# A change to a kernel

A Trainium2 kernel in Tile for eight cores. Each change is traced through the code before it is run; then its result is given, and at the end why.

## The inputs

From the reference program:

~~~python
kernel_name = 'mk_recurrent_d1_jaxref_r4_e9a0b2'
~~~

The reference program's inputs, by name, type and shape, before any split over the cores:

~~~text
L0_attn_x: bfloat16 [4, 1024, 256]
L0_attn_W_in: bfloat16 [8, 1024, 256]
L0_attn_conv_w: bfloat16 [8, 512, 4]
L0_attn_conv_b: bfloat16 [8, 512]
L0_attn_W_x: bfloat16 [8, 48, 512]
L0_attn_W_dt: bfloat16 [8, 512, 16]
L0_attn_b_dt: bfloat16 [8, 512]
L0_attn_A_log: bfloat16 [8, 512, 16]
L0_attn_D_par: bfloat16 [8, 512]
L0_attn_W_out: bfloat16 [8, 256, 512]
L0_ffn_Wr: bfloat16 [256, 8]
L0_ffn_W1: bfloat16 [8, 256, 1024]
L0_ffn_b1: bfloat16 [8, 1024]
L0_ffn_W2: bfloat16 [8, 1024, 256]
L0_ffn_b2: bfloat16 [8, 256]
~~~

## The kernel

This version passes the check below.

~~~python
from collections import deque
from contextlib import ExitStack
from concourse import mybir, bass
from concourse.libnrt import get_dma_mask_from_physical, logical_to_physical_core_id, PhysicalAddress
from concourse.masks import make_identity
BF = mybir.dt.bfloat16
F = mybir.dt.float32
ACT = mybir.ActivationFunctionType
OP = mybir.AluOpType
POOL = mybir.EngineType.Pool
DEPTH, T, TC, NCH = 8, 1024, 512, 2
NS = 16
FMAX = 3.4028234663852886e38
LIM = 1048576.0
XLIM = 1e24
MANUAL = {mybir.EngineType.Activation, mybir.EngineType.PE}
def input_shard_spec():
    row = ("core_a", "core_b")
    return {
        "L0_attn_x": (row, None, None),
        "L0_attn_conv_w": (None, "hbm", None),
        "L0_attn_conv_b": (None, "hbm"),
        "L0_attn_W_dt": (None, "hbm", None),
        "L0_attn_b_dt": (None, "hbm"),
        "L0_attn_A_log": (None, "hbm", None),
        "L0_attn_D_par": (None, "hbm"),
    }
def kernel(tc, ins, outs):
    nc = tc.nc
    V, S, G, PE, SY = nc.vector, nc.scalar, nc.gpsimd, nc.tensor, nc.sync
    I = {k[3:]: v for k, v in ins.items()}
    I = {k.replace("attn_", "").replace("ffn_", ""): v for k, v in I.items()}
    out = outs[0]
    hs = SY.partition_id() % 2
    hv = V.partition_id() % 2
    with ExitStack() as st:
        cst = st.enter_context(tc.sbuf_pool(name="cst", bufs=1))
        dram = st.enter_context(tc.tile_pool(name="dr", bufs=1, space=bass.MemoryType.DRAM))
        ps = st.enter_context(tc.psum_pool(name="ps", bufs=2))
        psb = st.enter_context(tc.psum_pool(name="psb", bufs=4))
        psy = st.enter_context(tc.psum_pool(name="psy", bufs=1))
        def cl_tile(shape, dt, name):
            return ps.tile(shape, dt, name=name, tag="cl")
        idb = cst.tile([128, 128], BF, name="idb")
        make_identity(nc, idb[:])
        idf = cst.tile([128, 128], F, name="idf")
        make_identity(nc, idf[:])
        onec = cst.tile([128, 1], BF, name="onec")
        V.memset(onec[:], 1.0)
        ones = cst.tile([1, 128], BF, name="ones")
        V.memset(ones[:], 1.0)
        pown = cst.tile([1, NCH, TC], F, name="pown")
        ppar = cst.tile([1, NCH, TC], F, name="ppar")
        x32 = cst.tile([128, 2, T], F, name="x32")
        xb = cst.tile([128, 2, 3 + T], BF, name="xb")
        xto = cst.tile([128, 4, 256], BF, name="xto")
        gate = cst.tile([128, 4, 256], BF, name="gate")
        acc = cst.tile([128, 4, 256], F, name="acc")
        xob = cst.tile([128, 2, 4, 128], BF, name="xob")
        oh = cst.tile([128, 4, 8], F, name="oh")
        b1c = cst.tile([128, 8, 8], F, name="b1c")
        ur = cst.tile([128, NCH, 2, TC], BF, name="ur")
        yr = cst.tile([128, NCH, 2, TC], BF, name="yr")
        dB_d = [dram.tile([128 * 8193], BF, name=f"dB_d{i}") for i in range(2)]
        C_d = [dram.tile([16, TC], BF, name=f"C_d{i}") for i in range(2)]
        every = dram.tile([128, NCH, 8, 512], BF, name="every")
        def full(d, r):
            return d[0:128 * r].rearrange("(k r) -> k r", r=r)
        def diag(d, r):
            return d[:].rearrange("(k r) -> k r", r=r + 1)[:, 0:r].rearrange("k (n m) -> k n m", m=128)[:, :, 0]
        rt = st.enter_context(tc.sbuf_pool(name="rt", bufs=1))
        wt = st.enter_context(tc.sbuf_pool(name="wt", bufs=2))
        w1p = st.enter_context(tc.sbuf_pool(name="w1p", bufs=1))
        cc = st.enter_context(tc.collective(replica_groups=[list(range(8))], shared_outs=[ur[:], yr[:], every[:], ppar[:]], sems=8))
        def exchange(dst, src, sem):
            for arm in tc.SwitchCoreId([POOL], n=128):
                pd = logical_to_physical_core_id(arm.logical ^ 1, 0, trn_type="TRN2")
                mask = get_dma_mask_from_physical(arm.pa.phys, pd)
                pa = PhysicalAddress.from_phys(pd)
                cc.remote_dma(dst, src, remote_sem=sem, pid=pa.pnc, routing_id=pa.rid, dma_engine_mask=mask)
            cc.wait_inc(sem, bin(mask).count("1"), acquire=[dst])
        def prep_load(l):
            wi = w1p.tile([128, 4, 256], BF, name="wi")
            for j in range(2):
                SY.dma_start(wi[:, j, :], I["W_in"][l, bass.ds(hs * 256 + j * 128, 128), :])
                SY.dma_start(wi[:, 2 + j, :], I["W_in"][l, bass.ds(hs * 256 + 512 + j * 128, 128), :])
            cw = w1p.tile([128, 2, 4], BF, name="cw")
            SY.dma_start(cw[:], I["conv_w"][l].rearrange("(b p) r -> p b r", p=128))
            al = w1p.tile([128, 2, 16], BF, name="al")
            SY.dma_start(al[:], I["A_log"][l].rearrange("(b p) r -> p b r", p=128))
            vec = w1p.tile([128, 3, 2], BF, name="vec")
            for j, nm in enumerate(("conv_b", "b_dt", "D_par")):
                SY.dma_start(vec[:, j, :], I[nm][l].rearrange("(b p) -> p b", p=128))
            wd = w1p.tile([128, 2, 16], BF, name="wd")
            SY.dma_start(wd[:], I["W_dt"][l].rearrange("(b p) r -> p b r", p=128))
            wo = w1p.tile([128, 2, 2, 256], BF, name="wo")
            wx = w1p.tile([48, 2, 256], BF, name="wx")
            for s in range(2):
                off = hs * 256 if s == 0 else hs * (-256) + 256
                SY.dma_start(wx[:, s, :], I["W_x"][l, :, bass.ds(off, 256)])
                for db in range(2):
                    SY.dma_start(wo[:, db, s, :], I["W_out"][l, db * 128:(db + 1) * 128, bass.ds(off, 256)])
            return wi, cw, al, vec, wd, wo, wx
        def prep(l, W, loads):
            wi, cw, al, vec, wd, wo, wx = loads
            bias = wt.tile([128, 2, 2], F, name="bias")
            V.tensor_copy(bias[:], vec[:, 0:2, :])
            W["bias"] = bias
            dcw = w1p.tile([128, 8, 128], BF, name="dcw")
            for b in range(2):
                G.tensor_tensor(dcw[:, 4 * b:4 * b + 4], idb[:].unsqueeze(1).to_broadcast([128, 4, 128]), cw[:, b, :].unsqueeze(2).to_broadcast([128, 4, 128]), OP.mult)
            A = wt.tile([128, 2, NS], F, name="A")
            S.activation(A[:], al[:], ACT.Exp)
            V.tensor_scalar(A[:], A[:], -1.0, None, OP.mult)
            W["A"] = A
            dD = wt.tile([128, 2, 128], BF, name="dD")
            G.tensor_tensor(dD[:], idb[:].unsqueeze(1).to_broadcast([128, 2, 128]), vec[:, 2, :].unsqueeze(2).to_broadcast([128, 2, 128]), OP.mult)
            W["dD"] = dD
            yield 1
            wxt = wt.tile([128, 4, 49], BF, name="wxt")
            V.memset(wxt[:, :, 48:49], 1.0)
            p = cl_tile([128, 4, 48], BF, "p_wx")
            for q in range(4):
                PE.transpose(p[:, q, :], wx[:, q // 2, (q % 2) * 128:(q % 2 + 1) * 128], idb[0:48, 0:48])
            S.activation(wxt[:, :, 0:48], p[:], ACT.Copy)
            W["wxt"] = wxt
            yield 1
            wdt = wt.tile([16, 2, 128], BF, name="wdt")
            p = cl_tile([16, 2, 128], BF, "p_wd")
            for cb in range(2):
                PE.transpose(p[:, cb, :], wd[:, cb, :], idb[:])
            S.activation(wdt[:], p[:], ACT.Copy)
            W["wdt"] = wdt
            yield 1
            wz = wt.tile([128, 2, 2, 128], BF, name="wz")
            p = cl_tile([128, 2, 2, 128], BF, "p_wz")
            for db in range(2):
                for cb in range(2):
                    PE.transpose(p[:, db, cb, :], wi[:, 2 + cb, db * 128:(db + 1) * 128], idb[:])
            S.activation(wz[:], p[:], ACT.Copy)
            W["wz"] = wz
            yield 1
            wk = wt.tile([128, 2, 2, 4, 128], BF, name="wk")
            for db in range(2):
                for cb in range(2):
                    p = cl_tile([128, 4, 128], F, "p_wk")
                    for k in range(4):
                        PE.matmul(p[:, k, :], wi[:, cb, db * 128:(db + 1) * 128], dcw[:, cb * 4 + k, :], start=True, stop=True)
                    S.activation(wk[:, db, cb], p[:], ACT.Copy)
                    yield 1
            W["wk"] = wk
            wot = wt.tile([128, 4, 2, 128], BF, name="wot")
            p = cl_tile([128, 4, 2, 128], BF, "p_wo")
            for q in range(4):
                for db in range(2):
                    PE.transpose(p[:, q, db, :], wo[:, db, q // 2, (q % 2) * 128:(q % 2 + 1) * 128], idb[:])
                if q == 1:
                    yield 1
            S.activation(wot[:], p[:], ACT.Copy)
            W["wot"] = wot
            yield 1
        def router():
            xo32 = rt.tile([128, 2, 4, 128], F, name="xo32")
            for db in range(2):
                V.tensor_copy(xo32[:, db].rearrange("p (c b) k -> p c (b k)", b=2), x32[:, db, :].rearrange("p (c h k) -> p c h k", h=2, k=256)[:, :, bass.ds(hv, 1), :].squeeze(2))
            G.tensor_copy(xob[:], xo32[:])
            wr32 = rt.tile([128, 2, 8], F, name="wr32")
            V.tensor_copy(wr32[:], wr[:])
            pl = cl_tile([128, 4, 8], F, "pl")
            for c in range(4):
                for db in range(2):
                    PE.matmul(pl[:, c, :], xo32[:, db, c, :], wr32[:, db, :], start=(db == 0), stop=(db == 1))
            lg = rt.tile([128, 4, 8], F, name="lg")
            V.tensor_copy(lg[:], pl[:])
            mx = rt.tile([128, 4], F, name="mx")
            V.reduce_max(mx[:], lg[:], axis=mybir.AxisListType.X)
            mxb = mx[:].unsqueeze(2).to_broadcast([128, 4, 8])
            yield 1
            sh = rt.tile([128, 4, 8], F, name="sh")
            V.tensor_tensor(sh[:], lg[:], mxb, OP.subtract)
            S.activation(sh[:], sh[:], ACT.Exp)
            sm = rt.tile([128, 4], F, name="sm")
            V.reduce_sum(sm[:], sh[:], axis=mybir.AxisListType.X)
            pm = rt.tile([128, 4], F, name="pm")
            V.reciprocal(pm[:], sm[:])
            rank = rt.tile([128, 4, 8], F, name="rank")
            for e in range(8):
                V.memset(rank[:, :, e], float(8 - e))
            V.tensor_tensor(oh[:], lg[:], mxb, OP.is_ge)
            V.tensor_tensor(oh[:], oh[:], rank[:], OP.mult)
            V.reduce_max(mx[:], oh[:], axis=mybir.AxisListType.X)
            V.tensor_tensor(oh[:], oh[:], mxb, OP.is_equal)
            V.tensor_tensor(oh[:], oh[:], pm[:].unsqueeze(2).to_broadcast([128, 4, 8]), OP.mult)
            yield 1
            pb = cl_tile([128, 8, 8], BF, "pb")
            for fb in range(8):
                PE.transpose(pb[:, fb, :], b1r[:, fb * 128:(fb + 1) * 128], idb[0:8, 0:8])
            V.tensor_copy(b1c[:], pb[:])
            yield 1
        with ExitStack() as s1:
            p1 = s1.enter_context(tc.sbuf_pool(name="p1", bufs=1))
            xt = p1.tile([128, 8, 256], BF, name="xt")
            for q in range(2):
                SY.dma_start(xt[:, 4 * q:4 * q + 4, :], I["x"][0].rearrange("(t p) d -> p t d", p=128)[:, 4 * q:4 * q + 4, :])
            loads0 = prep_load(0)
            wr = rt.tile([128, 2, 8], BF, name="wr")
            SY.dma_start(wr[:], I["Wr"][:, :].rearrange("(b p) e -> p b e", p=128))
            b1r = rt.tile([8, 1024], BF, name="b1r")
            SY.dma_start(b1r[:], I["b1"][:, :])
            z = p1.tile([128, 4096], BF, name="zeros")
            G.memset(z[:], 0.0)
            for d in dB_d:
                for hh in range(2):
                    SY.dma_start(full(d, 8192)[:, hh * 4096:(hh + 1) * 4096], z[:])
            st6 = p1.tile([128, 8, 6], F, name="st6")
            mv = p1.tile([128, 8, 2], F, name="mv")
            for t in range(8):
                V.bn_stats(st6[:, t, :], xt[:, t, :])
                V.bn_aggr(mv[:, t, :], st6[:, t, :])
            rstd = p1.tile([128, 8], F, name="rstd")
            V.tensor_scalar(rstd[:], mv[:, :, 1], 1e-5, None, OP.add)
            S.activation(rstd[:], rstd[:], ACT.Ln)
            S.activation(rstd[:], rstd[:], ACT.Exp, scale=-0.5)
            xn = p1.tile([128, 8, 256], F, name="xn")
            for t in range(8):
                V.tensor_scalar(xn[:, t, :], xt[:, t, :], mv[:, t, 0:1], rstd[:, t:t + 1], OP.subtract, OP.mult)
            V.memset(xb[:, :, 0:3], 0.0)
            for q in range(2):
                for db in range(2):
                    pt = cl_tile([128, 512], F, "pt")
                    for j in range(4):
                        PE.transpose(pt[:, j * 128:(j + 1) * 128], xn[:, 4 * q + j, db * 128:(db + 1) * 128], idf[:])
                    S.activation(xb[:, db, 3 + q * 512:3 + (q + 1) * 512], pt[:], ACT.Copy)
                    V.tensor_copy(x32[:, db, q * 512:(q + 1) * 512], pt[:])
            V.tensor_copy(xto[:].rearrange("p (c b) d -> p c b d", b=2), xt[:].rearrange("p (c h b) d -> p c h b d", h=2, b=2)[:, :, bass.ds(hv, 1), :, :].squeeze(2))
            Ws = {0: {}}
            for _ in prep(0, Ws[0], loads0):
                pass
        apool = st.enter_context(tc.sbuf_pool(name="apool", bufs=7))
        hpool = st.enter_context(tc.sbuf_pool(name="hpool", bufs=5))
        ctp = st.enter_context(tc.sbuf_pool(name="ctp", bufs=5))
        qp = st.enter_context(tc.sbuf_pool(name="qp", bufs=3))
        cl = st.enter_context(tc.sbuf_pool(name="cl", bufs=2))
        c1 = st.enter_context(tc.sbuf_pool(name="c1", bufs=1))
        def pre(l, c, W, R):
            i = l * NCH + c
            t0 = c * TC
            R["W"] = W
            u = cl.tile([128, 2, TC], BF, name="u")
            px = [cl_tile([128, TC], F, f"px{cb}") for cb in range(2)]
            for cb in range(2):
                for k in range(4):
                    for db in range(2):
                        PE.matmul(px[cb][:], W["wk"][:, db, cb, k, :], xb[:, db, t0 + k:t0 + k + TC], start=(k == 0 and db == 0), stop=(k == 3 and db == 1))
                    if k == 1 or (k == 3 and cb == 0):
                        yield 1
            for cb in range(2):
                S.activation(u[:, cb], px[cb][:], ACT.Silu, bias=W["bias"][:, 0, cb:cb + 1])
            V.tensor_scalar(u[:], u[:], LIM, None, OP.min)
            exchange(ur[:, c], u[:], cc.sems[c])
            R["u"] = u
            hold[0] = 1
            yield 1
            zs = cl.tile([128, 2, TC], BF, name="zs")
            pz = [cl_tile([128, TC], F, f"pz{cb}") for cb in range(2)]
            for cb in range(2):
                for db in range(2):
                    PE.matmul(pz[cb][:], W["wz"][:, db, cb, :], xb[:, db, 3 + t0:3 + t0 + TC], start=(db == 0), stop=(db == 1))
                if cb == 0:
                    yield 1
            for cb in range(2):
                S.activation(zs[:, cb], pz[cb][:], ACT.Silu)
            hold[0] = 0
            R["zs"] = zs
            yield 4
            us = [u[:, 0, :], u[:, 1, :], ur[:, c, 0, :], ur[:, c, 1, :]]
            pd = cl_tile([49, TC], F, "pd")
            for q in range(4):
                PE.matmul(pd[:], W["wxt"][:, q, :], us[q], start=(q == 0), stop=(q == 3))
            xd = c1.tile([49, TC], BF, name="xd")
            V.tensor_scalar(xd[:], pd[:], LIM, -LIM, OP.min, OP.max)
            cd, dd = C_d[i % 2], dB_d[i % 2]
            SY.dma_start(cd[:], xd[32:48, :])
            pbt = cl_tile([128, 4, NS], F, "pbt")
            for kb in range(4):
                for q in range(4):
                    PE.matmul(pbt[:, kb, :], us[q][:, kb * 128:(kb + 1) * 128], W["wxt"][:, q, 16:32], start=(q == 0), stop=(q == 3))
                if kb == 1:
                    yield 1
            bt = c1.tile([128, 4, NS], BF, name="bt")
            V.tensor_scalar(bt[:], pbt[:], LIM, -LIM, OP.min, OP.max)
            SY.dma_start(diag(dd, 8192), bt[:].rearrange("p b n -> p (b n)"))
            dB0 = qp.tile([128, 4, 4, 128], BF, name="dB")
            V.tensor_tensor(dB0[:], idb[:].unsqueeze(1).unsqueeze(1).to_broadcast([128, 4, 4, 128]), bt[:, :, 0:4].unsqueeze(3).to_broadcast([128, 4, 4, 128]), OP.mult)
            yield 1
            dl = cl.tile([128, 2, TC], BF, name="dl")
            pdt = [cl_tile([128, TC], F, f"pdt{cb}") for cb in range(2)]
            for cb in range(2):
                PE.matmul(pdt[cb][:], W["wdt"][:, cb, :], xd[0:16, :], start=True, stop=True)
            for cb in range(2):
                S.activation(dl[:, cb], pdt[cb][:], ACT.Softplus, bias=W["bias"][:, 1, cb:cb + 1])
            R["dB"] = [dB0]
            R["cb"] = []
            for q in range(4):
                if q > 0:
                    dB = qp.tile([128, 4, 4, 128], BF, name="dB")
                    SY.dma_start(dB[:], full(dd, 8192).rearrange("p (b n m) -> p b n m", n=16, m=128)[:, :, 4 * q:4 * q + 4, :])
                    R["dB"].append(dB)
                ct = qp.tile([128, 4, TC], BF, name="cbt")
                SY.dma_start(ct[:], cd[4 * q:4 * q + 4, :].unsqueeze(0).to_broadcast([128, 4, TC]))
                R["cb"].append(ct)
            yield 1
            du = c1.tile([128, 2, TC], BF, name="du")
            V.tensor_tensor(du[:], dl[:], u[:], OP.mult)
            R["dl"] = dl
            yield 1
            pT = cl_tile([128, 2, 4, 128], BF, "pT")
            for cb in range(2):
                for kb in range(4):
                    PE.transpose(pT[:, cb, kb, :], du[:, cb, kb * 128:(kb + 1) * 128], idb[:])
            duT = cl.tile([128, 2, 4, 128], BF, name="duT")
            S.activation(duT[:], pT[:], ACT.Copy)
            R["duT"] = duT
            yield 1
            yield 1
            xa = c1.tile([49, TC], BF, name="xa")
            S.activation(xa[:], xd[:], ACT.Abs)
            pm_ = cl_tile([1, TC], F, "pmass")
            for cb in range(2):
                PE.matmul(pm_[:], onec[:], zs[:, cb, :], start=(cb == 0), stop=False)
            PE.matmul(pm_[:], onec[0:49], xa[:], start=False, stop=True)
            if l == 0:
                S.activation(pown[:, c, :], pm_[:], ACT.Copy)
            else:
                ms = c1.tile([1, TC], F, name="ms")
                S.activation(ms[:], pm_[:], ACT.Copy)
                G.tensor_tensor(pown[:, c, :], pown[:, c, :], ms[:], OP.add)
            if l == DEPTH - 1:
                exchange(ppar[:, c], pown[:, c], cc.sems[6 + c])
            yield 1
        def post(l, c, R):
            W, py = R["W"], R["py"]
            t0 = c * TC
            yg = c1.tile([128, 2, TC], BF, name="yg")
            for cb in range(2):
                V.scalar_tensor_tensor(yg[:, cb], R["zs"][:, cb], LIM, py[:, cb], OP.min, OP.mult)
            exchange(yr[:, c], yg[:], cc.sems[2 + c])
            yield 4
            ys = [yg[:, 0, :], yg[:, 1, :], yr[:, c, 0, :], yr[:, c, 1, :]]
            po = [cl_tile([128, TC], F, f"po{db}") for db in range(2)]
            for db in range(2):
                for q in range(4):
                    PE.matmul(po[db][:], W["wot"][:, q, db, :], ys[q], start=(q == 0), stop=(q == 3))
                V.tensor_tensor(x32[:, db, t0:t0 + TC], po[db][:], x32[:, db, t0:t0 + TC], OP.add)
                if l < DEPTH - 1:
                    V.tensor_scalar(xb[:, db, 3 + t0:3 + t0 + TC], x32[:, db, t0:t0 + TC], XLIM, -XLIM, OP.min, OP.max)
                yield 1 if db == 0 else 2
        def moe_load(e):
            w1 = c1.tile([128, 2, 1024], BF, name="w1")
            w2 = c1.tile([128, 8, 256], BF, name="w2")
            b2 = c1.tile([1, 256], BF, name="b2")
            SY.dma_start(w1[:], I["W1"][e].rearrange("(b p) f -> p b f", p=128))
            SY.dma_start(w2[:], I["W2"][e].rearrange("(b p) f -> p b f", p=128))
            SY.dma_start(b2[:], I["b2"][e:e + 1, :])
            return w1, w2, b2
        def moe(e, loads):
            w1, w2, b2 = loads
            h = c1.tile([128, 8, 512], BF, name="h")
            for fb in range(8):
                ph = cl_tile([128, 512], F, "ph")
                for db in range(2):
                    PE.matmul(ph[:], w1[:, db, fb * 128:(fb + 1) * 128], xob[:, db].rearrange("p c k -> p (c k)"), start=(db == 0), stop=(db == 1))
                S.activation(h[:, fb, :], ph[:], ACT.Gelu, bias=b1c[:, fb, e:e + 1])
                hold[0] = 1 if fb < 7 else 0
                yield 1
            for c in range(4):
                po = cl_tile([128, 256], F, "po")
                for fb in range(8):
                    PE.matmul(po[:], h[:, fb, c * 128:(c + 1) * 128], w2[:, fb, :], start=(fb == 0), stop=False)
                    if fb == 3:
                        yield 1
                PE.matmul(po[:], ones[:], b2[:], start=False, stop=True)
                if e == 0:
                    V.tensor_scalar(acc[:, c, :], po[:], oh[:, c, e:e + 1], None, OP.mult)
                else:
                    V.scalar_tensor_tensor(acc[:, c, :], po[:], oh[:, c, e:e + 1], acc[:, c, :], OP.mult, OP.add)
                yield 1
            if e == 7:
                S.activation(gate[:], acc[:], ACT.Silu)
        def final(c):
            t0 = c * TC
            xf = c1.tile([128, 2, 256], F, name="xf")
            V.tensor_copy(xf[:], x32[:, :, t0:t0 + TC].rearrange("p b (h k) -> p b h k", h=2)[:, :, bass.ds(hv, 1), :].squeeze(2))
            init = 0.0 if c == 0 else pown[:, c - 1, TC - 1:TC]
            V.tensor_tensor_scan(pown[:, c, :], pown[:, c, :], ppar[:, c, :], init, OP.max, OP.max)
            ok = c1.tile([1, 256], BF, name="ok")
            V.tensor_scalar(ok[:].unsqueeze(1), pown[:, c, :].rearrange("p (h k) -> p h k", h=2)[:, bass.ds(hv, 1), :], 0.99 * LIM, None, OP.is_lt)
            pk = cl_tile([128, 2], F, "pk")
            for b in range(2):
                PE.matmul(pk[:, b:b + 1], ok[:, b * 128:(b + 1) * 128], onec[0:1], start=True, stop=True)
            keep = c1.tile([128, 2], F, name="keep")
            V.tensor_copy(keep[:], pk[:])
            yield 1
            pf = cl_tile([128, 2, 256], F, "pf")
            for b in range(2):
                for db in range(2):
                    PE.transpose(pf[:, b, db * 128:(db + 1) * 128], xf[:, db, b * 128:(b + 1) * 128], idf[:])
            s = c1.tile([128, 2, 256], F, name="sfin")
            V.tensor_scalar(s[:], pf[:], FMAX, -FMAX, OP.min, OP.max)
            o = c1.tile([128, 512], BF, name="o")
            for b in range(2):
                V.scalar_tensor_tensor(s[:, b], s[:, b], keep[:, b:b + 1], gate[:, 2 * c + b, :], OP.mult, OP.mult)
            V.tensor_tensor(o[:], s[:].rearrange("p b d -> p (b d)"), xto[:, 2 * c:2 * c + 2, :].rearrange("p b d -> p (b d)"), OP.add)
            inc = cc.remote_dma_broadcast_einops(every[:, c], o[:], remote_sem=cc.sems[4 + c], repeat="R p f -> S p R f")
            cc.wait_inc(cc.sems[4 + c], inc, acquire=[every[:, c]])
            for b in range(4):
                for hh in range(2):
                    (SY if hh == 0 else S).dma_start(out[b, t0 + 256 * hh:t0 + 256 * hh + 256, :].rearrange("(b p) d -> p b d", p=128), every[:, c, 2 * b + hh, :].rearrange("p (b d) -> p b d", b=2))
            yield 1
        hold = [0]
        class Side:
            def __init__(self, *gens):
                self.q, self.wait = deque(gens), 0
            def step(self):
                if self.wait > 0:
                    self.wait -= 1
                    return False
                while self.q:
                    d = next(self.q[0], None)
                    if d is None:
                        self.q.popleft()
                        continue
                    self.wait = d - 1
                    return True
                return False
            def drain(self):
                while self.q:
                    self.wait = 0
                    self.step()
        n = DEPTH * NCH
        LA, LAG, LB, NSTEP = 12, 8, 2, 32
        Rs = {0: {}}
        order = [(q, cb, j) for q in range(4) for cb in range(2) for j in range(4)]
        def emit_exp(i, s):
            R = Rs[i]
            q, cb, j = order[s]
            if j % 2 == 0:
                R.setdefault("a", {})[s // 2] = apool.tile([128, 2, TC], F, name="a")
            S.activation(R["a"][s // 2][:, j % 2, :], R["dl"][:, cb, :], ACT.Exp, scale=R["W"]["A"][:, cb, 4 * q + j:4 * q + j + 1])
        def emit_b(i, s):
            R = Rs[i]
            q, cb, j = order[s]
            bp = psb.tile([128, TC], F, name="bp")
            for kb in range(4):
                PE.matmul(bp[:, kb * 128:(kb + 1) * 128], R["duT"][:, cb, kb, :], R["dB"][q][:, kb, j, :], start=True, stop=True)
            R.setdefault("bs", {})[s] = bp
        def emit_y(i, s):
            R = Rs[i]
            q, cb, j = order[s]
            if s == 0:
                R["py"] = psy.tile([128, 2, TC], F, name="py")
            py = R["py"]
            if q == 0 and j == 0:
                PE.matmul(py[:, cb, :], R["W"]["dD"][:, cb, :], R["u"][:, cb, :], start=True, stop=False)
            PE.matmul(py[:, cb, :], idb[:], R["ct"].pop(s), start=False, stop=(q == 3 and j == 3))
        with tc.manual_schedule(engines=MANUAL):
            Side(pre(0, 0, Ws[0], Rs[0])).drain()
            exp_at, y_q = [0, 0], deque()
            hc = ml = None
            b_at = [0, 0]
            moe_at = {2 * e + 1: e for e in range(7)} | {14: 7}
            def advance_exp(i, s, most):
                while most > 0:
                    ei, es = exp_at
                    if ei >= n or ei * NSTEP + es > i * NSTEP + s + LA or ei not in Rs or "dl" not in Rs[ei]:
                        return
                    emit_exp(ei, es)
                    es += 1
                    exp_at[:] = [ei, es] if es < NSTEP else [ei + 1, 0]
                    most -= 1
            def advance_b(i, s):
                while b_at[0] * NSTEP + b_at[1] <= i * NSTEP + s + LB:
                    bi, bs = b_at
                    if bi >= n or bi not in Rs or "duT" not in Rs[bi]:
                        return
                    emit_b(bi, bs)
                    bs += 1
                    b_at[:] = [bi, bs] if bs < NSTEP else [bi + 1, 0]
            for i in range(n):
                l, c = divmod(i, NCH)
                chain, fill = [], []
                if i > 0:
                    def late(i=i):
                        yield LAG + 1
                        while any(a == i - 1 for a, _ in y_q):
                            yield 1
                        yield from post(*divmod(i - 1, NCH), Rs[i - 1])
                    chain.append(late())
                if i == 0:
                    fill.append(router())
                if c == 0 and l + 1 < DEPTH:
                    Ws[l + 1] = {}
                    fill.append(prep(l + 1, Ws[l + 1], prep_load(l + 1)))
                if i + 1 in moe_at:
                    ml = moe_load(moe_at[i + 1])
                if i in moe_at:
                    fill.append(moe(moe_at[i], mloads))
                mloads = ml
                if i + 1 < n:
                    ln, cn = divmod(i + 1, NCH)
                    Rs[i + 1] = {}
                    chain.append(pre(ln, cn, Ws[ln], Rs[i + 1]))
                if i == n - 1:
                    chain.append(final(0))
                chain, fill = Side(*chain), Side(*fill)
                if c == 0 and l + 1 < DEPTH:
                    fill.wait = 3
                new = cl.tile([128, 2, NS], F, name="hc")
                for s in range(NSTEP):
                    q, cb, j = order[s]
                    if not hold[0]:
                        advance_exp(i, s, 3 if s == 0 and i == 0 else 2)
                    while exp_at[0] < i or exp_at[0] == i and exp_at[1] <= s:
                        advance_exp(i, s, 1)
                    if s == NSTEP - 1:
                        chain.drain()
                        fill.drain()
                    R = Rs[i]
                    advance_b(i, s)
                    if j % 2 == 0:
                        H = hpool.tile([128, 2, TC], BF, name="H")
                    init = 0.0 if c == 0 else hc[:, cb, 4 * q + j:4 * q + j + 1]
                    V.tensor_tensor_scan(H[:, j % 2, :], R["a"][s // 2][:, j % 2, :], R["bs"].pop(s)[:], init, OP.mult, OP.add)
                    if j % 2 == 1:
                        R["a"].pop(s // 2)
                        if c < NCH - 1:
                            G.tensor_copy(new[:, cb, 4 * q + j - 1:4 * q + j + 1], H[:, :, TC - 1])
                        ct = ctp.tile([128, 2, TC], BF, name="ct")
                        G.tensor_tensor(ct[:], H[:], R["cb"][q][:, j - 1:j + 1, :], OP.mult)
                        R.setdefault("ct", {})
                        for k in range(2):
                            R["ct"][s - 1 + k] = ct[:, k, :]
                            y_q.append((i, s - 1 + k))
                    most = 2
                    while y_q and most > 0:
                        yi, ys_ = y_q[0]
                        if i * NSTEP + s - (yi * NSTEP + ys_) < LAG or (ys_ < 4 and yi == i and s < LAG + 3):
                            break
                        y_q.popleft()
                        emit_y(yi, ys_)
                        most -= 1
                    if s < NSTEP - 1:
                        busy = chain.step()
                        if not busy or s % 3 == 0:
                            fill.step()
                hc = new
            while y_q:
                emit_y(*y_q.popleft())
            Side(post(DEPTH - 1, 1, Rs[n - 1]), final(1)).drain()
~~~

## The check

Each version is built for the chip and then run in the instruction-level simulator with its race detector on. The run must end, and the outputs must be finite and agree with the reference within bounds. A version can fail by a data race, a semaphore race, a deadlock, NaN or inf, wrong values, a read of memory that it has not written, or a refusal by the build. The simulator fills memory that was never written with NaN and refuses most reads of bytes that still belong to an earlier tile. Tile gives a tile its slot at its first write; tiles of one tag take their slots in the order in which the code first writes them, while other ready work may be reordered; a deadlock over slots is found when the kernel is built. The race detector takes semaphore waits and drains, with what follows from them, as order. Queue order serves between TensorE's matmuls and transposes, except in the row-tile case below; on another engine it does not order a compute instruction's write after an earlier compute instruction's read, whatever the distance. It also counts as data races, when nothing orders them, two engines on one PSUM bank and 32-partition quadrant, reads included; two matmuls from different row tiles of one tiling mode into one bank and quadrant; and two Pool instructions in which different Q7 cores both read or both write the same 16 partitions, the cores being counted from each operand's start partition. A wait on an engine's compute instruction covers its earlier compute instructions. Most reads of SBUF or PSUM bytes last written under another tensor's name are refused, padding included.

## Change 1, to the kernel above

~~~diff
--- before.py
+++ after.py
@@ -13,7 +13,7 @@
 FMAX = 3.4028234663852886e38
 LIM = 1048576.0
 XLIM = 1e24
-MANUAL = {mybir.EngineType.Activation, mybir.EngineType.PE}
+MANUAL = {mybir.EngineType.Activation, mybir.EngineType.PE, mybir.EngineType.DVE}
 def input_shard_spec():
     row = ("core_a", "core_b")
     return {
@@ -237,7 +237,7 @@
             for _ in prep(0, Ws[0], loads0):
                 pass
         apool = st.enter_context(tc.sbuf_pool(name="apool", bufs=7))
-        hpool = st.enter_context(tc.sbuf_pool(name="hpool", bufs=5))
+        hpool = st.enter_context(tc.sbuf_pool(name="hpool", bufs=7))
         ctp = st.enter_context(tc.sbuf_pool(name="ctp", bufs=5))
         qp = st.enter_context(tc.sbuf_pool(name="qp", bufs=3))
         cl = st.enter_context(tc.sbuf_pool(name="cl", bufs=2))
@@ -248,19 +248,19 @@
             R["W"] = W
             u = cl.tile([128, 2, TC], BF, name="u")
             px = [cl_tile([128, TC], F, f"px{cb}") for cb in range(2)]
-            for cb in range(2):
-                for k in range(4):
-                    for db in range(2):
+            for db in range(2):
+                for cb in range(2):
+                    for k in range(4):
                         PE.matmul(px[cb][:], W["wk"][:, db, cb, k, :], xb[:, db, t0 + k:t0 + k + TC], start=(k == 0 and db == 0), stop=(k == 3 and db == 1))
-                    if k == 1 or (k == 3 and cb == 0):
+                    if db == 0 or cb == 0:
                         yield 1
             for cb in range(2):
                 S.activation(u[:, cb], px[cb][:], ACT.Silu, bias=W["bias"][:, 0, cb:cb + 1])
+            R["u"] = u
+            hold[0] = 1
+            yield 1
             V.tensor_scalar(u[:], u[:], LIM, None, OP.min)
             exchange(ur[:, c], u[:], cc.sems[c])
-            R["u"] = u
-            hold[0] = 1
-            yield 1
             zs = cl.tile([128, 2, TC], BF, name="zs")
             pz = [cl_tile([128, TC], F, f"pz{cb}") for cb in range(2)]
             for cb in range(2):
@@ -277,28 +277,28 @@
             pd = cl_tile([49, TC], F, "pd")
             for q in range(4):
                 PE.matmul(pd[:], W["wxt"][:, q, :], us[q], start=(q == 0), stop=(q == 3))
-            xd = c1.tile([49, TC], BF, name="xd")
-            V.tensor_scalar(xd[:], pd[:], LIM, -LIM, OP.min, OP.max)
-            cd, dd = C_d[i % 2], dB_d[i % 2]
-            SY.dma_start(cd[:], xd[32:48, :])
+            xd = cl.tile([49, TC], BF, name="xd")
+            R["xd"] = xd
             pbt = cl_tile([128, 4, NS], F, "pbt")
             for kb in range(4):
                 for q in range(4):
                     PE.matmul(pbt[:, kb, :], us[q][:, kb * 128:(kb + 1) * 128], W["wxt"][:, q, 16:32], start=(q == 0), stop=(q == 3))
                 if kb == 1:
                     yield 1
+            V.tensor_scalar(xd[:], pd[:], LIM, -LIM, OP.min, OP.max)
+            cd, dd = C_d[i % 2], dB_d[i % 2]
+            SY.dma_start(cd[:], xd[32:48, :])
+            yield 1
             bt = c1.tile([128, 4, NS], BF, name="bt")
             V.tensor_scalar(bt[:], pbt[:], LIM, -LIM, OP.min, OP.max)
             SY.dma_start(diag(dd, 8192), bt[:].rearrange("p b n -> p (b n)"))
-            dB0 = qp.tile([128, 4, 4, 128], BF, name="dB")
-            V.tensor_tensor(dB0[:], idb[:].unsqueeze(1).unsqueeze(1).to_broadcast([128, 4, 4, 128]), bt[:, :, 0:4].unsqueeze(3).to_broadcast([128, 4, 4, 128]), OP.mult)
-            yield 1
             dl = cl.tile([128, 2, TC], BF, name="dl")
             pdt = [cl_tile([128, TC], F, f"pdt{cb}") for cb in range(2)]
             for cb in range(2):
                 PE.matmul(pdt[cb][:], W["wdt"][:, cb, :], xd[0:16, :], start=True, stop=True)
             for cb in range(2):
                 S.activation(dl[:, cb], pdt[cb][:], ACT.Softplus, bias=W["bias"][:, 1, cb:cb + 1])
+            dB0 = qp.tile([128, 4, 4, 128], BF, name="dB")
             R["dB"] = [dB0]
             R["cb"] = []
             for q in range(4):
@@ -313,7 +313,7 @@
             du = c1.tile([128, 2, TC], BF, name="du")
             V.tensor_tensor(du[:], dl[:], u[:], OP.mult)
             R["dl"] = dl
-            yield 1
+            V.tensor_tensor(dB0[:], idb[:].unsqueeze(1).unsqueeze(1).to_broadcast([128, 4, 4, 128]), bt[:, :, 0:4].unsqueeze(3).to_broadcast([128, 4, 4, 128]), OP.mult)
             pT = cl_tile([128, 2, 4, 128], BF, "pT")
             for cb in range(2):
                 for kb in range(4):
@@ -323,12 +323,15 @@
             R["duT"] = duT
             yield 1
             yield 1
+        def mass(l, c, R):
             xa = c1.tile([49, TC], BF, name="xa")
-            S.activation(xa[:], xd[:], ACT.Abs)
+            S.activation(xa[:], R["xd"][:], ACT.Abs)
+            yield 1
             pm_ = cl_tile([1, TC], F, "pmass")
             for cb in range(2):
-                PE.matmul(pm_[:], onec[:], zs[:, cb, :], start=(cb == 0), stop=False)
+                PE.matmul(pm_[:], onec[:], R["zs"][:, cb, :], start=(cb == 0), stop=False)
             PE.matmul(pm_[:], onec[0:49], xa[:], start=False, stop=True)
+            yield 2
             if l == 0:
                 S.activation(pown[:, c, :], pm_[:], ACT.Copy)
             else:
@@ -348,13 +351,15 @@
             yield 4
             ys = [yg[:, 0, :], yg[:, 1, :], yr[:, c, 0, :], yr[:, c, 1, :]]
             po = [cl_tile([128, TC], F, f"po{db}") for db in range(2)]
-            for db in range(2):
-                for q in range(4):
-                    PE.matmul(po[db][:], W["wot"][:, q, db, :], ys[q], start=(q == 0), stop=(q == 3))
-                V.tensor_tensor(x32[:, db, t0:t0 + TC], po[db][:], x32[:, db, t0:t0 + TC], OP.add)
-                if l < DEPTH - 1:
-                    V.tensor_scalar(xb[:, db, 3 + t0:3 + t0 + TC], x32[:, db, t0:t0 + TC], XLIM, -XLIM, OP.min, OP.max)
-                yield 1 if db == 0 else 2
+            for db in range(3):
+                if db < 2:
+                    for q in range(4):
+                        PE.matmul(po[db][:], W["wot"][:, q, db, :], ys[q], start=(q == 0), stop=(q == 3))
+                if db > 0:
+                    V.tensor_tensor(x32[:, db - 1, t0:t0 + TC], po[db - 1][:], x32[:, db - 1, t0:t0 + TC], OP.add)
+                    if l < DEPTH - 1:
+                        V.tensor_scalar(xb[:, db - 1, 3 + t0:3 + t0 + TC], x32[:, db - 1, t0:t0 + TC], XLIM, -XLIM, OP.min, OP.max)
+                yield 1
         def moe_load(e):
             w1 = c1.tile([128, 2, 1024], BF, name="w1")
             w2 = c1.tile([128, 8, 256], BF, name="w2")
@@ -380,6 +385,7 @@
                     if fb == 3:
                         yield 1
                 PE.matmul(po[:], ones[:], b2[:], start=False, stop=True)
+                yield 1
                 if e == 0:
                     V.tensor_scalar(acc[:, c, :], po[:], oh[:, c, e:e + 1], None, OP.mult)
                 else:
@@ -467,6 +473,7 @@
             Side(pre(0, 0, Ws[0], Rs[0])).drain()
             exp_at, y_q = [0, 0], deque()
             hc = ml = None
+            ploads = prep_load(1)
             b_at = [0, 0]
             moe_at = {2 * e + 1: e for e in range(7)} | {14: 7}
             def advance_exp(i, s, most):
@@ -489,6 +496,7 @@
             for i in range(n):
                 l, c = divmod(i, NCH)
                 chain, fill = [], []
+                fill.append(mass(l, c, Rs[i]))
                 if i > 0:
                     def late(i=i):
                         yield LAG + 1
@@ -500,11 +508,13 @@
                     fill.append(router())
                 if c == 0 and l + 1 < DEPTH:
                     Ws[l + 1] = {}
-                    fill.append(prep(l + 1, Ws[l + 1], prep_load(l + 1)))
+                    fill.insert(0, prep(l + 1, Ws[l + 1], ploads))
+                elif c == 1 and l + 2 < DEPTH:
+                    ploads = prep_load(l + 2)
                 if i + 1 in moe_at:
                     ml = moe_load(moe_at[i + 1])
                 if i in moe_at:
-                    fill.append(moe(moe_at[i], mloads))
+                    fill.insert(0, moe(moe_at[i], mloads))
                 mloads = ml
                 if i + 1 < n:
                     ln, cn = divmod(i + 1, NCH)
@@ -513,8 +523,6 @@
                 if i == n - 1:
                     chain.append(final(0))
                 chain, fill = Side(*chain), Side(*fill)
-                if c == 0 and l + 1 < DEPTH:
-                    fill.wait = 3
                 new = cl.tile([128, 2, NS], F, name="hc")
                 for s in range(NSTEP):
                     q, cb, j = order[s]
~~~

### Trace

1. The diff, in order.
- `MANUAL` gains DVE, so Vector instructions keep code order, like ACT and PE.
- `hpool` goes from 5 to 7 bufs (2 KiB each per partition).
- `pre`: the px loops become db, cb, k; the `u` clamp and `exchange` move past a yield.
- `xd` moves from `c1` to `cl` (two slots) and is kept in `R["xd"]`; its clamp and the `cd` store move after the pbt matmuls.
- `dB0`: the `qp.tile` call moves below the Softplus lines and its write moves after the `du` product; tag `dB` in `qp`, 3 bufs, 4 KiB.
- `mass` is split out of `pre`: tiles `xa`, `pm_`, `ms`; `pown`; sems 6 and 7.
- `post`: the adds run one trip behind the matmuls.
- `moe`: a yield before the `acc` update.
- Main loop: `ploads` is loaded early, `mass` goes in `fill`, prep and moe are inserted in front, and `fill.wait` is dropped.

2. `MANUAL` and Vector order. Can a Vector instruction wait on something that a later Vector instruction produces? The places to test are scans, `u` and `xd` clamps, the `dB0` product and the po adds. A scan at step s needs `bs[s]`, from `emit_b`, which `advance_b` issues up to s+2. It also needs `a`, issued up to 12 ahead. The tile writes are taken hunk by hunk below.

3. `hpool` and space. Growth is 2×2 KiB plus 1 KiB for `xd`. Rough sums per partition: cst 40, rt 7, wt 17.5, w1p 7.4, apool 28, hpool 14, ctp 10, qp 24, cl 18.3 and c1 30 KiB. That makes about 196 KiB against the roughly 208 KiB that the Trainium skill's SBUF page gives as usable. `p1` is closed before the later pools open, so space holds by about 12 KiB.

4. px reorder. Accumulation into px[0] starts at `k == 0 and db == 0` and stops at `k == 3 and db == 1`. In the new nest the first matmul on px[0] is db 0, k 0 and the last is db 1, k 3; px[1] is the same. The two are separate tiles, hence separate banks, so one start flag does not clear the other's bits. The yield condition `db == 0 or cb == 0` gives three yields. Silu comes after all sixteen matmuls, so the values hold.

5. The `u` clamp after the yield. Does anything read `u` unclamped? The pd matmuls, `du` and `exchange` all follow the clamp in code. `emit_y` for this i starts only in its own pass. Closed.

6. `xd` and pd/pbt. `pd` and `pbt` take the two `cl` PSUM slots. The clamp of `xd` releases `pd` before `bt` releases `pbt`, and `pdt0` and `pdt1` come after both in code. A fill tile taken between them can wait for the clamp, which does not depend on that tile.

7. The `dB0` hunk. Three lines matter:
`dB0 = qp.tile([128, 4, 4, 128], BF, name="dB")`
`SY.dma_start(dB[:], full(dd, 8192)...` for q = 1, 2, 3
`V.tensor_tensor(dB0[:], idb[:]..., OP.mult)`, now after `yield 1` and `du`.
All four tiles carry the name `dB` and so one tag with `bufs=3`. The call to `tile()` still comes first, but a slot is given at first write. Is the order of first writes still harmless?

8. Running it for i = 0, in `Side(pre(0, 0, ...)).drain()`. No tile of the tag exists yet. First writes in code order are dB1 (slot A, DMA), dB2 (slot B, DMA), dB3 (slot C, DMA) and then dB0 by Vector. The fourth first write needs a slot released by dB1, dB2 or dB3. Before the change the order was dB0, dB1, dB2, dB3, and dB3 waited for the release of dB0, whose readers come first in the sequence.

9. Who releases dB1? Its only readers are `emit_b` matmuls using `R["dB"][q][:, kb, j, :]` with q = 1. `order` runs q outermost, so steps 0 to 7 use dB0, 8 to 15 dB1, 16 to 23 dB2 and 24 to 31 dB3. PE is in `MANUAL`, so matmuls of step 8 stand behind those of steps 0 to 7 in the PE queue. Step 0's matmul reads dB0 and must wait for the Vector product. That product waits for a slot from dB1, which waits for step 8's matmul, which is behind step 0's. The cycle is closed: dB0 write → release of dB1 → PE step 8 → PE step 0 → dB0 write.

10. Can anything break it? Could the DMA loads be reordered behind the dB0 write? SY is not in `MANUAL`, but tiles of one tag are first written in code order, so dB0 stays fourth. dB2 and dB3 are read at steps 16 and 24, later still. Might dB0 have its own tag from the variable name? The explicit `name="dB"` matches the loop tiles, as `name="hc"` does for the variable `new`. No other line frees a `dB` slot at i = 0. The `cbt` tag, also 3 bufs with four tiles, keeps its old order: its fourth DMA waits for early readers, and no earlier work waits for it.

11. Remaining hunks. `mass` reads `R["xd"]` and `R["zs"]`, both set when `pre` ran in the previous pass, and `cl` has two slots for them. `chain.drain()` at step 31 runs before `fill.drain()`; `final(0)` needs `pown[:, 0]` and `ppar[:, 0]`, finished in pass 14, while pass 15's `mass` handles c = 1. `post` with db = 2 does only the delayed add and clamp for `po[1]`; all its x32 and xb columns are still covered. `ploads` for layer l+2 is loaded when c == 1, after prep(l+1) has been drained, so the single `w1p` slots turn over in order. `mass` holds `pm_` over two fill steps while `chain` may take `cl` tiles; whether that interleaving always stays free of a wait on ACT order is not decided here, and it would be of the same kind anyway.

12. Weighing. The arithmetic, semaphores and space show nothing that fails. The slot cycle on tag `dB` is met at the first chunk, on every schedule, before any output exists, and a deadlock over slots is found when the kernel is built. The forecast is a deadlock, with the small doubt resting on how the tag is taken from the name.

Verdict before the run: it deadlocks (chance of passing: 4 in 100).

### Result

The version deadlocked.

~~~text
concourse.bass_interp.DeadlockException: Deadlock detected!
Tile dB_538 (needed by I-555, InstTensorTensor from kernel.py::316) is waiting for a slot of tag 'dB' (without tag= or offset=, a tile's tag is its name) of pool 'qp' (bufs=3); all of that tag's slots are held by dB_541, dB_545, dB_549.
Tile cbt_551 (needed by I-552, InstDMACopy from kernel.py::310) is waiting for a slot of tag 'cbt' (without tag= or offset=, a tile's tag is its name) of pool 'qp' (bufs=3); all of that tag's slots are held by cbt_539, cbt_543, cbt_547.
Tile wi_1304 (needed by I-1305, InstDMACopy from kernel.py::85) is waiting for a slot of tag 'wi' (without tag= or offset=, a tile's tag is its name) of pool 'w1p' (bufs=1); all of that tag's slots are held by wi_567.
Tile vec_1313 (needed by I-1314, InstDMACopy from kernel.py::93) is waiting for a slot of tag 'vec' (without tag= or offset=, a tile's tag is its name) of pool 'w1p' (bufs=1); all of that tag's slots are held by vec_576.
Tile wd_1317 (needed by I-1318, InstDMACopy from kernel.py::95) is waiting for a slot of tag 'wd' (without tag= or offset=, a tile's tag is its name) of pool 'w1p' (bufs=1); all of that tag's slots are held by wd_580.
Tile w1_2098 (needed by I-2101, InstDMACopy from kernel.py::367) is waiting for a slot of tag 'w1' (without tag= or offset=, a tile's tag is its name) of pool 'c1' (bufs=1); all of that tag's slots are held by w1_590.
Tile w2_2099 (needed by I-2102, InstDMACopy from kernel.py::368) is waiting for a slot of tag 'w2' (without tag= or offset=, a tile's tag is its name) of pool 'c1' (bufs=1); all of that tag's slots are held by w2_591.
Tile b2_2100 (needed by I-2103, InstDMACopy from kernel.py::369) is waiting for a slot of tag 'b2' (without tag= or offset=, a tile's tag is its name) of pool 'c1' (bufs=1); all of that tag's slots are held by b2_592.
[cut]
~~~

## Trying a fix

Step 9 found it: dB_538, needed by I-555 on line 316, waits while dB_541, dB_545 and dB_549 hold tag dB's three slots. The product must precede the loads. The same PE-order slip closes through wot once `fill.wait = 3` goes, so that returns too. The message is cut.

~~~diff
--- before.py
+++ after.py
@@ -300,4 +300,9 @@
                 S.activation(dl[:, cb], pdt[cb][:], ACT.Softplus, bias=W["bias"][:, 1, cb:cb + 1])
             dB0 = qp.tile([128, 4, 4, 128], BF, name="dB")
+            yield 1
+            du = c1.tile([128, 2, TC], BF, name="du")
+            V.tensor_tensor(du[:], dl[:], u[:], OP.mult)
+            R["dl"] = dl
+            V.tensor_tensor(dB0[:], idb[:].unsqueeze(1).unsqueeze(1).to_broadcast([128, 4, 4, 128]), bt[:, :, 0:4].unsqueeze(3).to_broadcast([128, 4, 4, 128]), OP.mult)
             R["dB"] = [dB0]
             R["cb"] = []
@@ -310,9 +315,4 @@
                 SY.dma_start(ct[:], cd[4 * q:4 * q + 4, :].unsqueeze(0).to_broadcast([128, 4, TC]))
                 R["cb"].append(ct)
-            yield 1
-            du = c1.tile([128, 2, TC], BF, name="du")
-            V.tensor_tensor(du[:], dl[:], u[:], OP.mult)
-            R["dl"] = dl
-            V.tensor_tensor(dB0[:], idb[:].unsqueeze(1).unsqueeze(1).to_broadcast([128, 4, 4, 128]), bt[:, :, 0:4].unsqueeze(3).to_broadcast([128, 4, 4, 128]), OP.mult)
             pT = cl_tile([128, 2, 4, 128], BF, "pT")
             for cb in range(2):
@@ -524,4 +524,6 @@
                     chain.append(final(0))
                 chain, fill = Side(*chain), Side(*fill)
+                if c == 0 and l + 1 < DEPTH:
+                    fill.wait = 3
                 new = cl.tile([128, 2, NS], F, name="hc")
                 for s in range(NSTEP):
~~~

dB0 now writes first; dB3 reuses its slot. In pass 0 the product at step 12 waits for matmul 15, which needs only scan 11, while `du` stays ahead of it. Without the restored wait, pass 2 puts the `wot` copy at step 9, `xa` behind it and `pm_` at step 11, before the `po` matmuls that free `wot`; with it `xa` moves to step 15. The remaining risk is another slot cycle under Vector order. Chance of passing: 80 in 100.

The patched version passed the check.

The run confirms that the patched version builds and passes the check; it was not run on a chip. The patch cures the fault, but "must precede the loads" is too strong: a separate slot for `dB0` would also serve. "needs only scan 11" leaves out `duT`, the dB1 load and earlier PE work. The restored `fill.wait = 3`, never tested alone, gives up the earlier fill; by the code a third `wot` slot is another place to mend. The `dB` and `cbt` loads come one step later.

## Why change 1 failed

The rule, from the build's slot handling: tiles of one tag take slots in code order of their first writes. The kernel printed first has the same tag and three slots, but writes `dB0` before the loop. The fourth writer there is the q = 3 tile, which waits for readers at steps 0 to 7 only.

For `wot`, by the code: a slot awaited on ACT must not depend on PE work that stands behind a matmul fed by later ACT work.

On a chip. The build stops while the instructions are being ordered, so no program exists and nothing reaches a chip.

The trace in hindsight. The cause was reached: steps 7 to 9 found it.

Step 9 says the slot "waits for step 8's matmul"; q = 1 covers steps 8 to 15, so dB1 is released only after step 15. The cycle stands either way.

Step 11 says `xd` and `zs` were "both set when `pre` ran in the previous pass"; for i = 0 they are set by the `drain()` before the loop. The conclusion holds.

The doubt in steps 10 and 12 about the tag is settled by the message. Step 11 left the interleaving of `mass` open. By the code, dropping `fill.wait` closes a cycle through `wot` and `xa` in pass 2. No run showed it: the failing build had already stopped, and the patched version restores the wait.

To carry over. When a change moves a tile's first write past other first writes of the same tag, list the new order of first writes against `bufs`, and check that the last reader of some holder can run while that write waits: it must need neither the waiting tile nor work that stands behind the write, or behind a reader of that tile, on an engine kept in code order. The position of the `tile()` call does not count. Where a change also drops a delay, recount the steps at which each engine kept in code order waits for a slot.
